# A change to a kernel

A Trainium2 kernel in Tile for eight cores. Each change is traced through the code before it is run; then its result is given, and at the end why.

## The inputs

From the reference program:

~~~python
kernel_name = 'mk_vit_tower_postln_d1_tok_img2048_r4_3fd0f7'
~~~

The reference program's inputs, by name, type and shape, before any split over the cores:

~~~text
x: bfloat16 [16, 256, 64, 2]
L0_tok_log_dt: bfloat16 [256]
L0_tok_log_w_real: bfloat16 [256, 64]
L0_tok_w_imag: bfloat16 [256, 64]
L0_attn_ln_w: bfloat16 [512]
L0_attn_ln_b: bfloat16 [512]
L0_attn_W_in: bfloat16 [512, 1536]
L0_attn_W_out: bfloat16 [512, 512]
L0_ffn_w1: bfloat16 [2048, 512]
L0_ffn_g1: bfloat16 [512]
L0_ffn_w2: bfloat16 [2048, 512]
L0_ffn_g2: bfloat16 [512]
L0_ffn_w3: bfloat16 [512, 2048]
L0_ffn_g3: bfloat16 [2048]
~~~

## The kernel

This version passes the check below.

~~~python
import math
import numpy as np
import concourse.tile as tile
from concourse import bass, mybir
from concourse.libnrt import PhysicalAddress, get_dma_mask_from_physical, logical_to_physical_core_id
F32 = mybir.dt.float32
BF16 = mybir.dt.bfloat16
F16 = mybir.dt.float16
I16 = mybir.dt.int16
Act = mybir.ActivationFunctionType
Alu = mybir.AluOpType
AX = mybir.AxisListType
GROUPS = [list(range(8))]
ALL = ("core_a", "core_b", "hbm")
MAGIC = float(1.5 * 2**23)
HALF = 1536.0
TWO_PI = 6.283185
def input_shard_spec():
    return {
        "x": (None, ALL, None, None),
        "L0_tok_log_dt": (ALL,),
        "L0_tok_log_w_real": (ALL, None),
        "L0_tok_w_imag": (ALL, None),
        "L0_ffn_w1": (ALL, None),
        "L0_ffn_w2": (ALL, None),
        "L0_ffn_w3": (None, ALL),
    }
def _rope_tables():
    d = np.arange(128) % 32
    inv = np.where(d < 16, 10000.0 ** (-(2.0 * (d // 2)) / 16.0), 0.0)
    ang = inv[:, None] * np.arange(256)[None, :]
    return np.concatenate([np.cos(ang), np.sin(ang)], 1).astype(np.float32)
def _const_blob(bf):
    eye = np.eye(128, dtype=np.float32)
    rot = np.zeros((128, 128), np.float32)
    swap = np.zeros((128, 128), np.float32)
    for f in range(128):
        swap[f ^ 1, f] = 1.0
        if f % 32 < 16:
            if f % 2 == 0:
                rot[f + 1, f] = -1.0
            else:
                rot[f - 1, f] = 1.0
    cols = [eye, 2.0 * eye, -eye, rot, swap, np.ones((128, 128), np.float32), _rope_tables()]
    blob = np.concatenate(cols, 1).astype(bf)
    idh = np.eye(128).astype(np.float16).view(np.uint16).view(bf)
    idh2 = (2.0 * np.eye(128)).astype(np.float16).view(np.uint16).view(bf)
    return np.concatenate([blob, idh, idh2], 1)
def _block_diag(bf):
    m = np.zeros((98, 32, 128), np.float32)
    for r in range(3):
        for h in range(32):
            m[32 * r + h, h] = np.arange(128)
    m[96:] = 1.0
    return m.astype(bf)
def _small_consts():
    sm = np.zeros((128, 48), np.float32)
    sm[0::2, 0] = 1.0
    sm[1::2, 0] = -1.0
    sm[:, 1] = -0.5
    sm[:, 2] = 0.5
    sm[:, 4:8] = 128.0 * np.arange(4)
    sm[:, 8:12] = np.arange(4)
    sm[:32, 16:48] = np.eye(32)
    return sm
def kernel(tc: tile.TileContext, ins: dict, outs: list) -> None:
    import ml_dtypes
    from contextlib import ExitStack
    nc = tc.nc
    out = outs[0]
    V, S, P, T = nc.vector, nc.scalar, nc.gpsimd, nc.tensor
    bf = ml_dtypes.bfloat16
    cblob = nc.inline_tensor(_const_blob(bf))
    cbd = nc.inline_tensor(_block_diag(bf))
    csm = nc.inline_tensor(_small_consts())
    phase = np.zeros((2, 2, 128), np.float32)
    phase[0, 1, :] = 192.0
    phase[1, 1, 0::2] = 0.25
    cph = nc.inline_tensor(phase.astype(bf))
    with ExitStack() as ctx:
        const = ctx.enter_context(tc.sbuf_pool(name="const", bufs=1))
        wts = ctx.enter_context(tc.sbuf_pool(name="wts", bufs=1))
        small_p = ctx.enter_context(tc.sbuf_pool(name="small", bufs=1))
        blob = const.tile([128, 6 * 128 + 512 + 256], BF16, name="blob")
        ident, ident2, nident, rot, swap, ones = (blob[:, i * 128 : (i + 1) * 128] for i in range(6))
        rope = [blob[:, 768:1024], blob[:, 1024:1280]]
        idh = blob[:, 1280:1408].bitcast(F16)
        idh2 = blob[:, 1408:1536].bitcast(F16)
        sm = const.tile([128, 48], F32, name="sm")
        mhalf = sm[:, 1:2]
        phalf = sm[:, 2:3]
        wtmp = ExitStack()
        wp = wtmp.enter_context(tc.sbuf_pool(name="wtmp", bufs=1, side="right"))
        ssm = ExitStack()
        sp = ssm.enter_context(tc.sbuf_pool(name="ssm", bufs=1))
        psa = ssm.enter_context(tc.psum_pool(name="psA", bufs=1))
        ldh = sp.tile([96, 1], BF16, name="ldh")
        prm = sp.tile([96, 2, 64], BF16, name="prm")
        bd = sp.tile([98, 32, 128], BF16, name="bd")
        L = sp.tile([98, 2, 64, 2], BF16, name="L")
        xc = sp.tile([128, 4, 128], BF16, name="xc")
        wraw = wp.tile([128, 3, 1024], BF16, name="wraw")
        wabs = wp.tile([128, 1024], BF16, name="wabs")
        w16 = wp.tile([128, 3, 1024], F16, name="w16")
        wT = wp.tile([128, 3, 1024], BF16, name="wT")
        onesf = wp.tile([128, 128], F32, name="onesf")
        thrice = lambda ap: ap.unsqueeze(0).to_broadcast([3, 32, ap.shape[-1]])
        nc.scalar.dma_start(out=ldh[:], in_=thrice(ins["L0_tok_log_dt"][:].unsqueeze(1)))
        nc.sync.dma_start(out=prm[:, 1, :], in_=thrice(ins["L0_tok_w_imag"][:, :]))
        nc.sync.dma_start(out=prm[:, 0, :], in_=thrice(ins["L0_tok_log_w_real"][:, :]))
        nc.gpsimd.dma_start(out=sm[:], in_=csm[:])
        nc.gpsimd.dma_start(out=L[96:98, :, :, :].rearrange("k e n p -> k e (n p)"), in_=cph[:])
        P.memset(onesf[:], 1.0)
        nc.sync.dma_start(out=bd[:, 0:16], in_=cbd[:, 0:16])
        nc.sync.dma_start(out=bd[:, 16:32], in_=cbd[:, 16:32])
        nc.sync.dma_start(out=xc[:].rearrange("q t j -> q t j"),
                          in_=ins["x"][:, :, :, :].rearrange("(t c) h n p -> (c h) t (n p)", t=4))
        nc.sync.dma_start(out=blob[:], in_=cblob[:])
        for k, (nm, j) in enumerate((("L0_ffn_w1", 2), ("L0_ffn_w2", 2), ("L0_ffn_w3", 4))):
            nc.sync.dma_start(out=wraw[:, k, :].rearrange("p (j d) -> p j d", j=j),
                              in_=ins[nm][:, :].rearrange("(j p) d -> p j d", p=128))
        winr = wp.tile([128, 4, 1536], BF16, name="winr")
        win = wts.tile([128, 4, 1536], BF16, name="win")
        wout = wts.tile([128, 4, 512], BF16, name="wout")
        lnwb = const.tile([128, 2, 4], BF16, name="lnwb")
        lnwbf = const.tile([128, 2, 4], F32, name="lnwbf")
        g12 = const.tile([128, 2, 512], BF16, name="g12")
        g3 = const.tile([128, 2048], BF16, name="g3")
        nc.sync.dma_start(out=winr[:], in_=ins["L0_attn_W_in"][:, :].rearrange("(a p) f -> p a f", p=128))
        nc.sync.dma_start(out=lnwb[:, 0, :], in_=ins["L0_attn_ln_w"][:].rearrange("(a p) -> p a", p=128))
        nc.sync.dma_start(out=lnwb[:, 1, :], in_=ins["L0_attn_ln_b"][:].rearrange("(a p) -> p a", p=128))
        nc.sync.dma_start(out=wout[:], in_=ins["L0_attn_W_out"][:, :].rearrange("(a p) f -> p a f", p=128))
        dth = sp.tile([96, 1], F32, name="dth")
        q4 = sp.tile([96, 4, 64], F32, name="q4")
        S.activation(dth[:], ldh[:], Act.Exp)
        S.activation(q4[:, 2, :], prm[:, 0, :], Act.Exp)
        tn = sp.tile([96, 2, 64], F32, name="tn")
        V.tensor_scalar(tn[:, 0, :], prm[:, 1, :], dth[:, 0:1], 1.0 / (2 * math.pi), op0=Alu.mult, op1=Alu.mult)
        V.tensor_scalar(tn[:, 1, :], tn[:, 0, :], MAGIC, -MAGIC, op0=Alu.add, op1=Alu.add)
        V.tensor_scalar(q4[:, 0, :], q4[:, 2, :], dth[:, 0:1], None, op0=Alu.mult)
        V.tensor_tensor(q4[:, 1, :], tn[:, 0, :], tn[:, 1, :], op=Alu.subtract)
        q4d = sp.tile([32, 4, 64, 2], F32, name="q4d")
        P.tensor_copy(q4[:, 3, :], prm[:, 1, :])
        P.tensor_copy(q4d[:], q4[0:32].unsqueeze(3).to_broadcast([32, 4, 64, 2]))
        hi = sp.tile([96, 2, 64], BF16, name="hi")
        r1 = sp.tile([96, 2, 64], F32, name="r1")
        mid = sp.tile([96, 2, 64], BF16, name="mid")
        r2 = sp.tile([96, 2, 64], F32, name="r2")
        V.tensor_copy(hi[:], q4[:, 0:2, :])
        V.tensor_tensor(r1[:], q4[:, 0:2, :], hi[:], op=Alu.subtract)
        V.tensor_copy(mid[:], r1[:])
        V.tensor_tensor(r2[:], r1[:], mid[:], op=Alu.subtract)
        for r, src in enumerate((hi, r1, r2)):
            rs = slice(32 * r, 32 * r + 32)
            V.tensor_copy(L[rs], src[rs].unsqueeze(3).to_broadcast([32, 2, 64, 2]))
        pb = psa.tile([128, 4, 32], F32, name="pb", tag="tr", bufs=2)
        for k in range(4):
            T.transpose(pb[:, k, :], q4d[:, k].rearrange("h n p -> h (n p)"), sm[:32, 16:48])
        b4 = sp.tile([128, 4, 32], F32, name="b4")
        V.tensor_copy(b4[:], pb[:])
        arn, tr_, wrn, wi = (b4[:, k, :] for k in range(4))
        eA = sp.tile([128, 32], F32, name="eA")
        th = sp.tile([128, 32], F32, name="th")
        am = sp.tile([128, 4, 32], F32, name="am")
        pmag = sp.tile([128, 4, 32], F32, name="pmag")
        inner = lambda ap: ap.unsqueeze(1).to_broadcast([128, 4, 32])
        P.tensor_tensor(am[:], inner(arn), sm[:, 4:8].unsqueeze(2).to_broadcast([128, 4, 32]), op=Alu.mult)
        with tc.high_priority():
            S.activation(eA[:], arn, Act.Exp, scale=-1.0)
            last_exp = S.activation(pmag[:], am[:], Act.Exp, scale=-1.0)
        sh = sp.tile([128, 32], F32, name="sh")
        sth = sp.tile([128, 32], F32, name="sth")
        t128 = sp.tile([128, 2, 32], F32, name="t128")
        V.tensor_scalar(t128[:, 0, :], tr_, 128.0, None, op0=Alu.mult)
        V.tensor_scalar(t128[:, 1, :], t128[:, 0, :], MAGIC, -MAGIC, op0=Alu.add, op1=Alu.add)
        V.tensor_tensor(t128[:, 0, :], t128[:, 0, :], t128[:, 1, :], op=Alu.subtract)
        ya = sp.tile([128, 2, 4, 32], F32, name="ya")
        V.tensor_tensor(ya[:, 0], inner(t128[:, 0, :]), sm[:, 8:12].unsqueeze(2).to_broadcast([128, 4, 32]), op=Alu.mult)
        V.tensor_scalar(ya[:, 1], ya[:, 0], 192.0, None, op0=Alu.add)
        V.tensor_scalar(ya[:, 0], ya[:, 0], 192.25, None, op0=Alu.add)
        pcs = sp.tile([128, 2, 4, 32], F32, name="pcs")
        sn = sp.tile([128, 32, 128], F16, name="sn")
        with tc.issue_after(last_exp.ins):
            S.activation(th[:], arn, Act.Tanh, scale=-0.5)
            S.activation(sh[:], tr_, Act.Sin, scale=TWO_PI / 2)
            S.activation(sth[:], tr_, Act.Sin, scale=TWO_PI)
            S.activation(pcs[:].rearrange("p k a h -> p (k a h)"),
                         ya[:].rearrange("p k a h -> p (k a h)").bitcast(I16)[:, 0::2], Act.Sin, scale=TWO_PI / 65536)
            for q in range(8):
                pe = psa.tile([128, 512], F32, name="pe", tag="pe", bufs=4)
                T.matmul(pe[:], lhsT=L[:, 1].rearrange("k n p -> k (n p)"),
                         rhs=bd[:, 4 * q : 4 * q + 4, :].rearrange("k h b -> k (h b)"), start=True, stop=True)
                last_sin = S.activation(sn[:, 4 * q : 4 * q + 4, :].rearrange("p h b -> p (h b)"),
                                        pe[:].bitcast(I16)[:, 0::2], Act.Sin, scale=TWO_PI / 65536)
        t12 = sp.tile([128, 2, 16, 32], F16, name="t12")
        pt = psa.tile([128, 512], BF16, name="pt", tag="tr", bufs=2)
        for t in range(4):
            T.transpose(pt[:, t * 128 : (t + 1) * 128], xc[:, t, :], ident)
        flat = lambda ap: ap.rearrange("p c h -> p (c h)")
        t1n = sp.tile([128, 512], BF16, name="t1n")
        V.tensor_copy(t1n[:], pt[:])
        P.tensor_copy(flat(t12[:, 0]), t1n[:])
        pt2 = psa.tile([128, 512], F32, name="pt2", tag="tr", bufs=2)
        T.matmul(pt2[:], lhsT=swap, rhs=t1n[:], start=True, stop=True)
        V.tensor_copy(flat(t12[:, 1]), pt2[:])
        G = sp.tile([128, 8, 32], F32, name="G")
        Er, Ei, Gr, Gi, D, tm, tm2, em1 = (G[:, i, :] for i in range(8))
        P.tensor_tensor(D, wrn, wrn, op=Alu.mult)
        P.tensor_tensor(tm2, wi, wi, op=Alu.mult)
        P.tensor_tensor(D, D, tm2, op=Alu.add)
        V.reciprocal(D, D)
        V.scalar_tensor_tensor(em1, eA[:], 1.0, th[:], op0=Alu.add, op1=Alu.mult)
        V.scalar_tensor_tensor(tm, sh[:], 2.0, sh[:], op0=Alu.mult, op1=Alu.mult)
        V.tensor_tensor(Ei, eA[:], sth[:], op=Alu.mult)
        V.tensor_tensor(tm, tm, eA[:], op=Alu.mult)
        V.tensor_tensor(Gr, Ei, wi, op=Alu.mult)
        V.tensor_tensor(Er, em1, tm, op=Alu.subtract)
        V.tensor_tensor(Gi, Ei, wrn, op=Alu.mult)
        V.tensor_tensor(tm, Er, wrn, op=Alu.mult)
        V.tensor_tensor(tm2, Er, wi, op=Alu.mult)
        V.tensor_tensor(Gr, Gr, tm, op=Alu.subtract)
        V.tensor_tensor(Gi, Gi, tm2, op=Alu.add)
        V.scalar_tensor_tensor(Gr, Gr, 2.0, D, op0=Alu.mult, op1=Alu.mult)
        V.scalar_tensor_tensor(Gi, Gi, -2.0, D, op0=Alu.mult, op1=Alu.mult)
        P.tensor_tensor(pcs[:], pcs[:], pmag[:].unsqueeze(1).to_broadcast([128, 2, 4, 32]), op=Alu.mult)
        Wc = sp.tile([128, 2, 4, 32], F32, name="Wc")
        tw = sp.tile([128, 2, 4, 32], F32, name="tw")
        Wb = sp.tile([128, 2, 4, 32], F16, name="Wb")
        Grb, Gib = inner(Gr), inner(Gi)
        P.tensor_tensor(Wc[:, 1], pcs[:, 1], Grb, op=Alu.mult)
        V.tensor_tensor(tw[:, 1], pcs[:, 0], Gib, op=Alu.mult)
        V.tensor_tensor(Wc[:, 0], pcs[:, 0], Grb, op=Alu.mult)
        V.tensor_tensor(tw[:, 0], pcs[:, 1], Gib, op=Alu.mult)
        V.scalar_tensor_tensor(Wb[:, 1], Wc[:, 1], -1.0, tw[:, 1], op0=Alu.mult, op1=Alu.subtract)
        V.tensor_tensor(Wc[:, 0], Wc[:, 0], tw[:, 0], op=Alu.subtract)
        V.tensor_scalar(Wb[:, 0], Wc[:, 0], sm[:, 0:1], None, op0=Alu.mult)
        Z = sp.tile([128, 2, 4, 16, 32], F16, name="Z")
        for a in range(4):
            for w in (1, 0):
                (P if w and a < 2 else V).tensor_tensor(
                    Z[:, w, a], t12[:, w], Wb[:, w, a, :].unsqueeze(1).to_broadcast([128, 16, 32]), op=Alu.mult)
        E = sp.tile([128, 32, 128], F16, name="E")
        mag = sp.tile([128, 32, 128], F16, name="mag")
        send = sp.tile([128, 16, 4, 32], F16, name="send")
        for q in range(8):
            hs = slice(4 * q, 4 * q + 4)
            pm = psa.tile([128, 512], F32, name="pm", tag="pe", bufs=4)
            last_pm = T.matmul(pm[:], lhsT=L[:, 0].rearrange("k n p -> k (n p)"),
                     rhs=bd[:, hs, :].rearrange("k h b -> k (h b)"), start=True, stop=True)
            with tc.issue_after(last_sin.ins):
                last_mag = S.activation(mag[:, hs, :].rearrange("p h b -> p (h b)"), pm[:], Act.Exp, scale=-1.0)
            V.tensor_tensor(E[:, hs, :], sn[:, hs, :], mag[:, hs, :], op=Alu.mult)
        for q in range(8):
            tag, bufs = (("px", 2), ("px", 2), ("pe", 4), ("pe", 4), ("pe", 4), ("pe", 4), ("tr", 2), ("tr", 2))[q]
            px = psa.tile([128, 4, 4, 16], F32, name="px", tag=tag, bufs=bufs)
            for hh in range(4):
                h = 4 * q + hh
                for w in range(2):
                    with tc.issue_after(last_pm.ins):
                        T.matmul(px[:, hh].rearrange("p a c -> p (a c)"), lhsT=E[:, h, :],
                                 rhs=Z[:, w, :, :, h].rearrange("p a c -> p (a c)"), start=w == 0, stop=w == 1,
                                 skip_group_check=True)
            o_, i_ = send[:, :, :, 4 * q : 4 * q + 4], px[:].rearrange("p h a c -> p c a h")
            if q in (2, 4, 5, 7):
                with tc.issue_after(last_mag.ins):
                    last_acopy = S.copy(o_, i_)
            else:
                last_send = V.tensor_copy(o_, i_)
        xg = wts.tile([128, 8, 256], F16, name="xg")
        with tc.collective(replica_groups=GROUPS, shared_outs=[xg[:]], sems=1) as cc:
            (recv,) = cc.sems
            inc = cc.remote_dma_broadcast_einops(
                xg[:], send[:].rearrange("p (s c) a h -> p s (c a h)", s=8), remote_sem=recv,
                rearrange="R P S F -> S P R F")
            cc.wait_inc(recv, inc, acquire=[xg[:]])
        ssm.close()
        wsum = wp.tile([128, 3], F32, name="wsum")
        wall = wp.tile([128, 8, 3], F32, name="wall")
        with tc.issue_after(last_send.ins):
            V.tensor_copy(lnwbf[:], lnwb[:])
            for a in range(4):
                V.tensor_scalar(win[:, a, :], winr[:, a, :], lnwbf[:, 0, a : a + 1], None, op0=Alu.mult)
            V.tensor_reduce(wsum[:, 2:3], wraw[:, 2, :], axis=AX.X, op=Alu.add, apply_absolute_value=True)
        with tc.issue_after(last_acopy.ins):
            for k in range(2):
                last_abs = S.activation(wabs[:], wraw[:, k, :], Act.Abs, accum_out=wsum[:, k : k + 1])
        with tc.collective(replica_groups=GROUPS, shared_outs=[wall[:]], sems=1) as cc:
            (recv,) = cc.sems
            inc = cc.remote_dma_broadcast_einops(wall[:], wsum[:], remote_sem=recv, repeat="R p f -> S p R f")
            cc.wait_inc(recv, inc, acquire=[wall[:]])
        nc.sync.dma_start(out=g12[:, 0, :], in_=ins["L0_ffn_g1"][:].unsqueeze(0).to_broadcast([128, 512]))
        nc.sync.dma_start(out=g12[:, 1, :], in_=ins["L0_ffn_g2"][:].unsqueeze(0).to_broadcast([128, 512]))
        nc.sync.dma_start(out=g3[:], in_=ins["L0_ffn_g3"][:].unsqueeze(0).to_broadcast([128, 2048]))
        xv = xg[:].rearrange("p r (c a h) -> p c a r h", c=2, a=4)
        qz = ctx.enter_context(tc.sbuf_pool(name="qz", bufs=2, reuse_waits="tile"))
        att = ExitStack()
        ap_ = att.enter_context(tc.sbuf_pool(name="att", bufs=1, reuse_waits="tile"))
        aw = att.enter_context(tc.sbuf_pool(name="attw", bufs=2, reuse_waits="tile"))
        psb = ctx.enter_context(tc.psum_pool(name="psB", bufs=1, reuse_waits="tile"))
        spares = []
        def bank(shape, dt, name):
            if spares:
                spares.append(spares.pop(0))
                n = math.prod(shape[1:])
                dims = " ".join(f"d{i}" for i in range(1, len(shape)))
                sizes = {f"d{i}": shape[i] for i in range(1, len(shape))}
                return spares[-1][:].bitcast(dt)[:, 0:n].rearrange(f"p ({dims}) -> p {dims}", **sizes)
            return psb.tile(shape, dt, name=name, tag="bank", bufs=8)
        qr = ap_.tile([128, 4, 512], BF16, name="qr")
        vt = ap_.tile([128, 8, 2, 4, 33], BF16, name="vt")
        P.memset(vt[:, :, :, :, 32:33], 1.0)
        def x2_into(ps, tt_i, stop):
            for a in range(4):
                T.matmul(ps[:, a * 128 : (a + 1) * 128], lhsT=xc_[:, a, tt_i * 128 : tt_i * 128 + 128],
                         rhs=idh2, start=(a == 0), stop=stop and a == 3, skip_group_check=True)
        def rstd_of(dst, var, eps, n=1):
            V.tensor_scalar(dst, var, eps, None, op0=Alu.add)
            P.tensor_tensor(dst, dst, mhalf if n == 1 else mhalf.to_broadcast([128, n]), op=Alu.pow)
        brow = ap_.tile([1, 1536], BF16, name="brow")
        pbrs = {}
        def bias_row(j):
            pbrs[j] = bank([128, 512], F32, "pbr")
            for a in range(4):
                T.matmul(pbrs[j][0:1, :], lhsT=lnwb[:, 1, a : a + 1], rhs=winr[:, a, j * 512 : j * 512 + 512],
                         start=a == 0, stop=a == 3)
        for j in range(2):
            bias_row(j)
            with tc.issue_after(last_abs.ins):
                S.copy(brow[:, j * 512 : j * 512 + 512], pbrs.pop(j)[0:1, :])
        pos_ = lambda ap: ap.rearrange("p (c r h) -> p c r h", c=2, r=8)
        pmu = bank([128, 512], F32, "pmu")
        for a in range(4):
            last_mu = T.matmul(pmu[:], lhsT=ones, rhs=xv[:, :, a], start=a == 0, stop=a == 3)
        with tc.issue_after(last_mu.ins):
            bias_row(2)
        mu = ap_.tile([128, 512], F16, name="mu")
        S.activation(mu[:], pmu[:], Act.Copy, scale=1.0 / 512)
        xc_ = ap_.tile([128, 4, 512], F16, name="xcen")
        wall3 = wts.tile([128, 8, 3, 1024], BF16, name="wall3")
        sq = wall3[:, 0, 0:2, :].rearrange("p k (e f) -> p (k e) f", e=2)
        for a in range(4):
            V.tensor_tensor(pos_(xc_[:, a, :]), xv[:, :, a], pos_(mu[:]), op=Alu.subtract)
            last_sq = S.activation(sq[:, a, :], xc_[:, a, :], Act.Square)
        wtot = wp.tile([128, 3], F32, name="wtot")
        smean = small_p.tile([128, 3], F32, name="smean")
        thr = small_p.tile([128, 2, 3], F32, name="thr")
        def weight_scale():
            V.tensor_reduce(wtot[:], wall[:].rearrange("p r k -> p k r"), axis=AX.X, op=Alu.add)
            ps_s = bank([128, 3], F32, "ps_s")
            T.matmul(ps_s[:], lhsT=onesf[:], rhs=wtot[:], start=True, stop=True)
            V.tensor_scalar(smean[:], ps_s[:], 1.0 / (2048 * 512), None, op0=Alu.mult)
            V.tensor_scalar(thr[:, 0, :], smean[:], 1e-8, 2.0 * math.atanh(0.5), op0=Alu.add, op1=Alu.mult)
            V.reciprocal(thr[:, 1, :], thr[:, 0, :])
            with tc.issue_after(last_sq.ins):
                S.copy(brow[:, 1024:1536], pbrs.pop(2)[0:1, :])
        lnp = small_p.tile([128, 2, 3], F32, name="lnp")
        warm = small_p.tile([128, 1], F32, name="warm")
        atn = small_p.tile([128, 3], F32, name="atn")
        def atanh_scale():
            S.activation(lnp[:, 0, :], smean[:], Act.Ln, bias=1.0, scale=1.0)
            S.activation(lnp[:, 1, :], smean[:], Act.Ln, bias=1.0, scale=-1.0)
            S.activation(warm[:], lnp[:, 0, 0:1], Act.Exp)
            with tc.issue_after(order["diag"].ins):
                V.tensor_tensor(atn[:], lnp[:, 0, :], lnp[:, 1, :], op=Alu.subtract)
        w1T, w2T = (wall3[:, :, k, :].rearrange("p r (a f) -> p r a f", a=4) for k in range(2))
        w3T = wall3[:, :, 2, :].rearrange("p r (a f) -> p r a f", a=2)
        kk = ap_.tile([128, 4, 512], BF16, name="kk")
        tabs = ap_.tile([128, 2, 512], BF16, name="tabs")
        veps = ap_.tile([128, 4], F32, name="veps")
        diag = ap_.tile([128, 2, 4, 128], F16, name="diag")
        srow = ap_.tile([1, 512], BF16, name="srow")
        rt = ap_.tile([128, 4], F32, name="rt")
        two = lambda ap: ap.rearrange("p (b s) -> p b s", b=2)
        order = {}
        def variance():
            pvar = bank([128, 4], F32, "pvar")
            for i in range(4):
                for a in range(4):
                    T.matmul(pvar[:, i : i + 1], lhsT=sq[:, a, i * 128 : i * 128 + 128], rhs=ones[:, 0:1], start=a == 0,
                             stop=a == 3, skip_group_check=True)
            order["veps"] = V.tensor_scalar(veps[:], pvar[:], 1.0 / 512, 1e-5, op0=Alu.mult, op1=Alu.add)
            P.tensor_tensor(rt[:], veps[:], mhalf.to_broadcast([128, 4]), op=Alu.pow)
        def diagonals():
            with tc.issue_after(order["w16"].ins):
                V.tensor_tensor(veps[:], veps[:], rt[:], op=Alu.mult)
                for k, src in enumerate((rt, veps)):
                    for i in range(4):
                        order["diag"] = V.tensor_scalar(diag[:, k, i, :], idh, src[:, i : i + 1], None, op0=Alu.mult)
        def spread_rstd():
            prs = bank([128, 512], F32, "prs")
            T.matmul(prs[:], lhsT=ones, rhs=diag[:, 0].rearrange("p i t -> p (i t)"), start=True, stop=True)
            for k in range(2):
                order["tabs"] = V.tensor_tensor(two(tabs[:, k, :]), rope[k].unsqueeze(1).to_broadcast([128, 2, 256]), two(prs[:]),
                                op=Alu.mult)
        def std_row():
            pst = bank([128, 512], F32, "pst")
            T.matmul(pst[0:1, :], lhsT=ones[:, 0:1], rhs=diag[:, 1].rearrange("p i t -> p (i t)"), start=True, stop=True)
            order["srow"] = S.copy(srow[:], pst[0:1, :])
        raw = {}
        def qk_tile(f, part):
            if part < 2:
                raw["k", f] = bank([128, 512], F32, "pq")
            pq = raw["k", f]
            for a in ((0, 1, 2, 3), (0, 1), (2, 3))[part]:
                T.matmul(pq[:], lhsT=win[:, a, f * 128 : (f + 1) * 128], rhs=xc_[:, a, :], start=a == 0, stop=False)
        def qk_bias(f):
            pq = raw.pop(("k", f))
            T.matmul(pq[:], lhsT=brow[:, f * 128 : f * 128 + 128], rhs=srow[:], start=False, stop=True)
            q0 = aw.tile([128, 512], BF16, name="q0", bufs=3)
            S.copy(q0[:], pq[:])
            return lambda: qk_rot(f, q0)
        def qk_rot(f, q0):
            pr = bank([128, 512], F32, "pr")
            T.matmul(pr[:], lhsT=rot, rhs=q0[:], start=True, stop=True)
            q1 = aw.tile([128, 512], BF16, name="q1")
            q2 = aw.tile([128, 512], BF16, name="q2")
            (V if f in (4, 0, 3) else P).tensor_tensor(two(q2[:]), two(q0[:]), two(tabs[:, 0, :]), op=Alu.mult)
            V.tensor_tensor(two(q1[:]), two(pr[:]), two(tabs[:, 1, :]), op=Alu.mult)
            V.tensor_tensor((kk if f >= 4 else qr)[:, f % 4, :], q1[:], q2[:], op=Alu.add)
        ctxq = ap_.tile([128, 8, 2, 128], BF16, name="ctxq")
        sc = 1.0 / math.sqrt(32.0)
        def ternary(k):
            with tc.issue_after(order["tabs" if k else "veps"].ins):
                V.tensor_scalar(w16[:, k, :], wraw[:, k, :], thr[:, 1, k : k + 1], HALF, op0=Alu.mult, op1=Alu.add)
                order["w16"] = V.tensor_scalar(w16[:, k, :], w16[:, k, :], HALF - 1.0, HALF + 1.0, op0=Alu.max, op1=Alu.min)
        def ternary_turn(k):
            pw = bank([128, 1024], F16, "pw")
            nj, na = (2, 4) if k < 2 else (4, 2)
            for a in range(na):
                for j in range(nj):
                    T.transpose(pw[:, (a * nj + j) * 128 : (a * nj + j + 1) * 128],
                                w16[:, k, (j * na + a) * 128 : (j * na + a + 1) * 128], idh)
            S.activation(wT[:, k, :], pw[:], Act.Copy, bias=-HALF)
        pTs = {}
        recs = ap_.tile([128, 8, 2, 4, 1], F32, name="recs")
        keep = lambda name, shape, dt: [[qz.tile(shape, dt, name=f"{name}{w}_{i}", bufs=1) for w in range(2)] for i in range(4)]
        hg_all, xt_all = keep("hg", [128, 512], F32), keep("xt", [128, 4, 128], BF16)
        def scores(ps, kv, qv, start, stop):
            for kc in range(2):
                for h in range(4):
                    hs = slice(32 * h, 32 * h + 32)
                    T.matmul(ps[h][:, kc, :], lhsT=kv[hs, kc * 128 : kc * 128 + 128], rhs=qv[hs, :], start=start, stop=stop,
                             skip_group_check=True)
        def stage_exp(u):
            b, g = divmod(u, 4)
            ps = [bank([128, 2, 256], F32, f"ps{h}") for h in range(4)]
            scores(ps, kk[:, g, b * 256 : b * 256 + 256], qr[:, g, b * 256 : b * 256 + 256], True, True)
            pTs[u] = []
            for h in range(4):
                p_ = aw.tile([128, 2, 256], BF16, name="pT", bufs=10)
                S.activation(p_[:], ps[h][:], Act.Exp, scale=sc)
                pTs[u].append(p_)
        def shifted(j):
            kqj = aw.tile([128, 2, 256], BF16, name="kqj")
            V.tensor_copy(kqj[:, 0, :], kk[:].rearrange("p g (b k) -> p (g b) k", b=2)[:, bass.ds(j, 1), :].rearrange("p o k -> p (o k)"))
            V.tensor_copy(kqj[:, 1, :], qr[:].rearrange("p g (b q) -> p (g b) q", b=2)[:, bass.ds(j, 1), :].rearrange("p o q -> p (o q)"))
            kj, qj = kqj[:, 0, :], kqj[:, 1, :]
            vj = vt[:, bass.ds(j, 1)].rearrange("p o k h d -> p (o k) h d")
            cj = ctxq[:, bass.ds(j, 1)].rearrange("p o c f -> p (o c) f")
            mx = aw.tile([128, 2, 4], BF16, name="mx")
            ps1 = [bank([128, 2, 256], F32, f"ps1{h}") for h in range(4)]
            scores(ps1, qj, kj, True, True)
            for h in range(4):
                V.tensor_reduce(mx[:, :, h], ps1[h][:], axis=AX.X, op=Alu.max)
            ps2 = [bank([128, 2, 256], F32, f"ps2{h}") for h in range(4)]
            pT = []
            for h in range(4):
                hs = slice(32 * h, 32 * h + 32)
                for kc in range(2):
                    T.matmul(ps2[h][:, kc, :], lhsT=kj[hs, kc * 128 : kc * 128 + 128], rhs=qj[hs, :], start=True, stop=False,
                             skip_group_check=True)
                    for qc in range(2):
                        T.matmul(ps2[h][:, kc, qc * 128 : qc * 128 + 128], lhsT=mx[:, qc, h : h + 1].to_broadcast([128, 128]),
                                 rhs=nident, start=False, stop=True, skip_group_check=True)
                p_ = aw.tile([128, 2, 256], BF16, name="pT", bufs=10)
                S.activation(p_[:], ps2[h][:], Act.Exp, scale=sc)
                pT.append(p_)
            for qc in range(2):
                rec = aw.tile([128, 4, 1], F32, name="rec")
                context(pT, qc, vj, cj[:, qc, :], rec[:])
        def stage_ctx(u, qc):
            b, g = divmod(u, 4)
            context(pTs[u], qc, vt[:, 2 * g + b], ctxq[:, 2 * g + b, qc, :], recs[:, u, qc])
        def context(pT, qc, v, dst, rec):
            pc = bank([128, 4, 33], F32, "pc")
            for h in range(4):
                for kc in range(2):
                    T.matmul(pc[:, h, :], lhsT=pT[h][:, kc, qc * 128 : qc * 128 + 128], rhs=v[:, kc, h, :],
                             start=kc == 0, stop=kc == 1, skip_group_check=True)
            V.reciprocal(rec, pc[:, :, 32:33])
            V.tensor_tensor(dst.rearrange("p (h d) -> p h d", h=4), pc[:, :, 0:32], rec.to_broadcast([128, 4, 32]),
                            op=Alu.mult)
        h1 = wts.tile([128, 4, 512], F32, name="h1")
        mv1 = small_p.tile([128, 4, 4], F32, name="mv1")
        scal = small_p.tile([128, 4, 40], F32, name="scal")
        state = [dict() for _ in range(4)]
        cTs, pos = {}, {}
        def project(i):
            pt_ = bank([128, 512], BF16, "ptc")
            for g in range(4):
                T.transpose(pt_[:, g * 128 : g * 128 + 128], ctxq[:, 2 * g + i // 2, i % 2, :], ident)
            cT = aw.tile([128, 512], BF16, name="cT")
            S.copy(cT[:], pt_[:])
            cTs[i] = cT
        col_of = lambda i: lambda j, n=1: scal[:, i, j : j + n]
        def residual(i):
            po = bank([128, 512], F32, "po")
            x2_into(po, i, False)
            for g in range(4):
                T.matmul(po[:], lhsT=cTs[i][:, g * 128 : g * 128 + 128], rhs=wout[:, g, :], start=False, stop=g == 3,
                         skip_group_check=True)
            pos[i] = po
            st = aw.tile([128, 6], F32, name="st2")
            V.bn_stats(st[:], po[:])
            V.bn_aggr(mv1[:, i, 0:2], st[:])
            rstd_of(mv1[:, i, 2:3], mv1[:, i, 1:2], 1e-5)
        def norm(i):
            V.scalar_tensor_tensor(mv1[:, i, 3:4], mv1[:, i, 0:1], -1.0, mv1[:, i, 2:3], op0=Alu.mult, op1=Alu.mult)
            S.activation(h1[:, i, :], pos[i][:], Act.Identity, bias=mv1[:, i, 3:4], scale=mv1[:, i, 2:3])
            col = col_of(i)
            V.tensor_scalar(col(0), mv1[:, i, 1:2], mv1[:, i, 2:3], mv1[:, i, 2:3], op0=Alu.mult, op1=Alu.mult)
            V.tensor_scalar(col(0), col(0), 1e-8, 1e-8, op0=Alu.add, op1=Alu.mult)
            P.tensor_tensor(col(0), col(0), phalf, op=Alu.pow)
        def gains(i):
            for w in range(2):
                (V if i < 1 or w and i < 2 else P).tensor_tensor(hg_all[i][w][:], h1[:, i, :], g12[:, w, :], op=Alu.mult)
        def gains_after(i):
            with tc.issue_after(zpow[0].ins):
                gains(i)
        def steps(i):
            col = col_of(i)
            for w in range(2):
                V.tensor_reduce(col(2 + w), hg_all[i][w][:], axis=AX.X, op=Alu.max, apply_absolute_value=True)
            V.tensor_scalar(col(4, 2), col(2, 2), col(0), 1.0 / 127.0, op0=Alu.max, op1=Alu.mult)
            V.reciprocal(col(8, 2), col(4, 2))
        def dequant(i):
            col = col_of(i)
            V.reciprocal(col(1), col(0))
            V.tensor_scalar(col(10, 2), col(4, 2), col(1), 0.5e-4, op0=Alu.mult, op1=Alu.mult)
            V.tensor_tensor(col(10, 2), col(10, 2), atn[:, 0:2], op=Alu.mult)
            V.tensor_tensor(col(22), col(11), col(11), op=Alu.mult)
            V.reciprocal(col(23), col(22))
            V.tensor_scalar(col(23), col(23), 1e-16, None, op0=Alu.mult)
        def quant_x2(i):
            col = col_of(i)
            xqT = []
            for w in range(2):
                xq = qz.tile([128, 512], F16, name=f"xq{w}", bufs=1)
                V.tensor_scalar(xq[:], hg_all[i][w][:], col(8 + w), HALF, op0=Alu.mult, op1=Alu.add)
                pt = bank([128, 512], F16, "ptq")
                for a in range(4):
                    T.transpose(pt[:, a * 128 : a * 128 + 128], xq[:, a * 128 : a * 128 + 128], idh)
                xt = xt_all[i][w]
                S.activation(xt[:].rearrange("p a t -> p (a t)"), pt[:], Act.Copy, bias=-HALF)
                xqT.append(xt)
            state[i].update(col=col, xqT=xqT)
        hhs, hg3s, hqs = {}, {}, {}
        def up(i, n):
            up_mm(i, n)
            up_post(i, n)
        pabs = {}
        def up_mm(i, n):
            xqT = state[i]["xqT"]
            pab = pabs.setdefault((i, n), [])
            for w, wt in enumerate((w1T, w2T)):
                if len(pab) < 2:
                    pab.append(bank([128, 512], F32, f"pu{w}"))
                for a in range(4):
                    T.matmul(pab[w][:], lhsT=xqT[w][:, a, :], rhs=wt[:, 2 * n : 2 * n + 2, a, :], start=a == 0, stop=a == 3)
        late = []
        def flush_max():
            while late:
                dst, src = late.pop(0)
                V.tensor_reduce(dst, src, axis=AX.X, op=Alu.max, apply_absolute_value=True)
        def up_post(i, n):
            if n == 0:
                hhs[i] = fw1.tile([128, 2048], BF16, name="hh")
                hg3s[i] = fw1.tile([128, 2048], BF16, name="hg3")
            col, hh, hg3, pab = state[i]["col"], hhs[i], hg3s[i], pabs[i, n]
            ns = slice(n * 512, n * 512 + 512)
            sl = fw1.tile([128, 512], F32, name="sl", bufs=3)
            S.activation(sl[:], pab[0][:], Act.Silu, scale=col(10))
            V.tensor_tensor(hh[:, ns], sl[:], pab[1][:], op=Alu.mult)
            junk = fw1.tile([128, 512], BF16, name="junk", bufs=1)
            S.activation(junk[:], hh[:, ns], Act.Square, accum_out=col(12 + n))
            (V if n == 3 else P).tensor_tensor(hg3[:, ns], hh[:, ns], g3[:, ns], op=Alu.mult)
            flush_max()
            late.append((col(16 + n), hg3[:, ns]))
        def v_tile(i, part):
            if part < 2:
                raw["v", i] = bank([128, 512], F32, "pv")
            pv = raw["v", i]
            for a in ((0, 1, 2, 3), (0, 1), (2, 3))[part]:
                T.matmul(pv[:], lhsT=xc_[:, a, i * 128 : (i + 1) * 128], rhs=win[:, a, 1024:1536], start=a == 0, stop=False)
        def v_bias(i):
            pv = raw.pop(("v", i))
            T.matmul(pv[:], lhsT=srow[:, i * 128 : i * 128 + 128], rhs=brow[:, 1024:1536], start=False, stop=True)
            S.activation(vt[:, i // 2 :: 2, i % 2, :, 0:32], pv[:].rearrange("p (g h d) -> p g h d", g=4, d=32),
                         Act.Copy, scale=rt[:, i : i + 1])
        rots = {}
        step = {
            "V": v_tile,
            "K": qk_tile,
            "k": lambda i, n: rots.update({i: qk_bias(i)}),
            "v": lambda i, n: v_bias(i),
            "L": lambda i, n: variance(),
            "w": lambda i, n: weight_scale(),
            "s": lambda i, n: std_row(),
            "a": lambda i, n: atanh_scale(),
            "D": lambda i, n: diagonals(),
            "l": lambda i, n: spread_rstd(),
            "R": lambda i, n: rots.pop(i)(),
            "q": lambda i, n: ternary(i),
            "W": lambda i, n: ternary_turn(i),
            "S": lambda i, n: stage_exp(i),
            "C": stage_ctx,
            "P": lambda i, n: project(i),
            "B": lambda i, n: residual(i),
            "H": lambda i, n: norm(i),
            "G": lambda i, n: gains(i),
            "X": lambda i, n: steps(i),
            "E": lambda i, n: dequant(i),
            "Q": lambda i, n: quant_x2(i),
            "M": up_mm,
            "A": up_post,
            "U": up,
        }
        def run(plan):
            for p in plan.split():
                step[p[0]](int(p[1]), int(p[2]))
        run("K40 w00 L00 K00 q00 D00 a00 V00 l00 V11 s00 V12 q10 K51 k40 k00 K52 R40 v00 R00 W00 v10 k50 q20 W10 K10 k10 W20 S00")
        with tc.collective(replica_groups=GROUPS, shared_outs=[wall3[:]], sems=1) as cc:
            d = wall3[:].rearrange("p r k f -> p r (k f)")
            inc = cc.remote_dma_broadcast_einops(d, wT[:].rearrange("p k f -> p (k f)"), remote_sem=cc.sems[0],
                                                 repeat="R p f -> S p R f")
            cc.wait_inc(cc.sems[0], inc, acquire=[wall3[:]])
        wtmp.close()
        fw1 = ctx.enter_context(tc.sbuf_pool(name="fw1", bufs=2, side="right", reuse_waits="tile"))
        run("R50 R10 C00 K60 k60 K20 k20 S10 C01 R60 R20 C10 K70 k70 C11 K30 k30 S20 R70 R30 C20 V20 v20 C21 S30 V30 v30 C30")
        run("C31 S40 P00 B00 C40 C41 P10 S50 H00 G00 C50 B10 C51 S60 X00 Q00 C60 C61 S70 M00 H10 E00 C70 C71")
        okel = small_p.tile([128, 64], BF16, name="okel")
        oks = small_p.tile([128, 64], BF16, name="oks")
        flag = small_p.tile([128, 2], F32, name="flag")
        flagi = small_p.tile([128, 1], mybir.dt.int32, name="flagi")
        rall = recs[:].rearrange("p u c h o -> p (u c h o)")
        V.tensor_scalar(oks[:], rall, math.exp(60.0), None, op0=Alu.is_le)
        V.scalar_tensor_tensor(okel[:], rall, math.exp(-60.0), oks[:], op0=Alu.is_ge, op1=Alu.mult)
        pk = bank([128, 64], F32, "pk")
        T.matmul(pk[:], lhsT=ones, rhs=okel[:], start=True, stop=True)
        V.tensor_reduce(flag[:, 0:1], pk[:], axis=AX.X, op=Alu.add)
        V.tensor_scalar(flagi[:], flag[:, 0:1], 8192.0, None, op0=Alu.not_equal)
        run("G10 X10 Q10 E10 M01")
        redo = nc.values_load(flagi[0:1, 0:1])
        with tc.If(redo != 0):
            spares.extend([bank([128, 512], F32, f"spare{i}") for i in range(4)])
            with tc.For_i(0, 8) as j:
                shifted(j)
            run("P00 B00 H00 G00 X00 Q00 P10 B10 H10 G10 X10 Q10 M00 E00 E10 M01")
            spares.clear()
        run("A00 P20 A01 P30 M02 B20 A02 B30")
        att.close()
        fw = ctx.enter_context(tc.sbuf_pool(name="ffw", bufs=2, reuse_waits="tile"))
        og = ctx.enter_context(tc.sbuf_pool(name="og", bufs=1))
        oall = og.tile([128, 8, 4, 512], BF16, name="oall")
        outv = out[:, :, :].rearrange("(r c) (k p) d -> p r (c k) d", r=8, k=2)
        zpow = {}
        def scales(i):
            col, hg3 = state[i]["col"], hg3s[i]
            flush_max()
            V.tensor_reduce(col(20), col(12, 4), axis=AX.X, op=Alu.add)
            V.scalar_tensor_tensor(col(24), col(20), 1e-8 / 2048, col(23), op0=Alu.mult, op1=Alu.add)
            zpow[i] = P.tensor_tensor(col(24), col(24), phalf, op=Alu.pow)
            V.tensor_reduce(col(21), col(16, 4), axis=AX.X, op=Alu.max)
            V.tensor_scalar(col(25), col(21), col(24), 1.0 / 127.0, op0=Alu.max, op1=Alu.mult)
            V.reciprocal(col(27), col(25))
            hq = fw.tile([128, 2048], F16, name="hq")
            hqs[i] = (hq, fw.tile([128, 16, 128], BF16, name="hqT", bufs=3))
            for u in range(2):
                V.tensor_scalar(hq[:, 1024 * u : 1024 * u + 1024], hg3[:, 1024 * u : 1024 * u + 1024], col(27), HALF,
                                op0=Alu.mult, op1=Alu.add)
            V.reciprocal(col(26), col(24))
            V.tensor_scalar(col(28), col(25), col(26), 0.5e-4, op0=Alu.mult, op1=Alu.mult)
            V.tensor_tensor(col(28), col(28), atn[:, 2:3], op=Alu.mult)
        def scales_now(i):
            flush_max()
            with tc.high_priority():
                scales(i)
        def turn(i, u):
            hq, hqT = hqs[i]
            pt = bank([128, 1024], F16, "pth")
            for k in range(8):
                T.transpose(pt[:, k * 128 : k * 128 + 128], hq[:, (8 * u + k) * 128 : (8 * u + k + 1) * 128], idh)
            dst = hqT[:, 8 * u : 8 * u + 8, :].rearrange("p k t -> p (k t)")
            S.activation(dst, pt[:], Act.Copy, bias=-HALF)
        pys = {}
        def to_first(cc, i, zo):
            for arm in tc.SwitchCoreId([mybir.EngineType.Pool, mybir.EngineType.SP], n=512):
                rank = arm.logical % 8
                dst = logical_to_physical_core_id(arm.logical - rank, arm.node_id_4, trn_type="TRN2")
                free = get_dma_mask_from_physical(arm.pa.phys, dst)
                engines = [e for e in range(16) if free >> e & 1]
                pa = PhysicalAddress.from_phys(dst)
                if rank:
                    cc.remote_dma(oall[:, rank, i, :], zo[:], remote_sem=cc.sems[i], pid=pa.pnc, routing_id=arm.pa.rid,
                                  dma_engine_mask=sum(1 << e for e in engines[:8]))
                else:
                    nc.sync.dma_start(out=outv[:, 0, i, :], in_=zo[:])
                    cc.wait_inc(cc.sems[i], 56, acquire=[oall[:, 1:8, i, :]])
                    nc.sync.dma_start(out=outv[:, 1:8, i, :], in_=oall[:, 1:8, i, :])
        def down(i, u):
            col, hqT = col_of(i), hqs[i][1]
            w = 256 if i == 3 else 512
            halves = [slice(a, a + w) for a in range(0, 512, w)]
            if u == 0:
                pys[i] = [bank([128, w], F32, f"py{n}") for n in range(len(halves))]
            else:
                z = fw.tile([128, 512], F32, name="z")
                stz = fw.tile([128, 2, 6], F32, name="stz")
            for n, hs in enumerate(halves):
                py = pys[i][n]
                for k in range(8 * u, 8 * u + 8):
                    T.matmul(py[:], lhsT=hqT[:, k, :], rhs=w3T[:, k // 2, k % 2, hs], start=k == 0, stop=k == 15)
                if u:
                    V.scalar_tensor_tensor(z[:, hs], py[:], col(28), h1[:, i, hs], op0=Alu.mult, op1=Alu.add)
                    V.bn_stats(stz[:, n, :], z[:, hs])
            if u == 0:
                return
            V.bn_aggr(col(35, 2), stz[:, 0 : len(halves), :].rearrange("p n s -> p (n s)"))
            rstd_of(col(37), col(36), 1e-5)
            zo = fw.tile([128, 512], BF16, name="zo")
            V.tensor_scalar(zo[:], z[:], col(35), col(37), op0=Alu.subtract, op1=Alu.mult)
            if i < 1:
                inc = cc.remote_dma_broadcast_einops(oall[:, :, i, :], zo[:], remote_sem=cc.sems[i],
                                                     repeat="R p f -> S p R f")
                cc.wait_inc(cc.sems[i], inc, acquire=[oall[:, :, i, :]])
                nc.sync.dma_start(out=outv[:, :, i, :], in_=oall[:, :, i, :])
            else:
                to_first(cc, i, zo)
        step.update({"G": lambda i, n: gains_after(i), "Z": lambda i, n: scales_now(i), "T": turn, "Y": down})
        run("M03 H20 A03 M10 Z00 A10 G20 M11 H30 T00 A11 X20 T01 M12 A12 Q20 G30 M13 A13 E20 X30 E30 Z10")
        with tc.collective(replica_groups=GROUPS, shared_outs=[oall[:, :, i, :] for i in range(4)], sems=4) as cc:
            run("Y00 Y01 Q30 U20 T10 T11 U21 U22 U23 Z20 Y10 U30 T20 T21 U31 U32 U33 Z30 Y11 Y20 T30 Y21 T31 Y30 Y31")
~~~

## The check

Each version is built for the chip and then run in the instruction-level simulator with its race detector on. The run must end, and the outputs must be finite and agree with the reference within bounds. A version can fail by a data race, a semaphore race, a deadlock, NaN or inf, wrong values, a read of memory that it has not written, or a refusal by the build. The simulator fills memory that was never written with NaN and refuses most reads of bytes that still belong to an earlier tile. Tile gives a tile its slot at its first write; tiles of one tag take their slots in the order in which the code first writes them, while other ready work may be reordered; a deadlock over slots is found when the kernel is built. The race detector takes semaphore waits and drains, with what follows from them, as order. Queue order serves between TensorE's matmuls and transposes, except in the row-tile case below; on another engine it does not order a compute instruction's write after an earlier compute instruction's read, whatever the distance. It also counts as data races, when nothing orders them, two engines on one PSUM bank and 32-partition quadrant, reads included; two matmuls from different row tiles of one tiling mode into one bank and quadrant; and two Pool instructions in which different Q7 cores both read or both write the same 16 partitions, the cores being counted from each operand's start partition. A wait on an engine's compute instruction covers its earlier compute instructions. Most reads of SBUF or PSUM bytes last written under another tensor's name are refused, padding included.

## Change 1, to the kernel above

~~~diff
--- before.py
+++ after.py
@@ -447,7 +447,7 @@
             scores(ps, kk[:, g, b * 256 : b * 256 + 256], qr[:, g, b * 256 : b * 256 + 256], True, True)
             pTs[u] = []
             for h in range(4):
-                p_ = aw.tile([128, 2, 256], BF16, name="pT", bufs=10)
+                p_ = aw.tile([128, 2, 256], BF16, name="pT", bufs=16)
                 S.activation(p_[:], ps[h][:], Act.Exp, scale=sc)
                 pTs[u].append(p_)
         def shifted(j):
@@ -472,7 +472,7 @@
                     for qc in range(2):
                         T.matmul(ps2[h][:, kc, qc * 128 : qc * 128 + 128], lhsT=mx[:, qc, h : h + 1].to_broadcast([128, 128]),
                                  rhs=nident, start=False, stop=True, skip_group_check=True)
-                p_ = aw.tile([128, 2, 256], BF16, name="pT", bufs=10)
+                p_ = aw.tile([128, 2, 256], BF16, name="pT", bufs=16)
                 S.activation(p_[:], ps2[h][:], Act.Exp, scale=sc)
                 pT.append(p_)
             for qc in range(2):
@@ -636,8 +636,8 @@
             cc.wait_inc(cc.sems[0], inc, acquire=[wall3[:]])
         wtmp.close()
         fw1 = ctx.enter_context(tc.sbuf_pool(name="fw1", bufs=2, side="right", reuse_waits="tile"))
-        run("R50 R10 C00 K60 k60 K20 k20 S10 C01 R60 R20 C10 K70 k70 C11 K30 k30 S20 R70 R30 C20 V20 v20 C21 S30 V30 v30 C30")
-        run("C31 S40 P00 B00 C40 C41 P10 S50 H00 G00 C50 B10 C51 S60 X00 Q00 C60 C61 S70 M00 H10 E00 C70 C71")
+        run("R50 R10 C00 K60 k60 S40 C01 K20 k20 S10 R60 V20 C10 R20 C11 S50 K70 v20 k70 C40 K30 k30 S20 R70 C41 R30 V30 v30 C20 C21")
+        run("S30 C50 C51 C30 S60 C31 P00 B00 P10 S70 C60 H00 G00 C61 B10 C70 X00 H10 C71 Q00")
         okel = small_p.tile([128, 64], BF16, name="okel")
         oks = small_p.tile([128, 64], BF16, name="oks")
         flag = small_p.tile([128, 2], F32, name="flag")
@@ -648,8 +648,10 @@
         pk = bank([128, 64], F32, "pk")
         T.matmul(pk[:], lhsT=ones, rhs=okel[:], start=True, stop=True)
         V.tensor_reduce(flag[:, 0:1], pk[:], axis=AX.X, op=Alu.add)
-        V.tensor_scalar(flagi[:], flag[:, 0:1], 8192.0, None, op0=Alu.not_equal)
-        run("G10 X10 Q10 E10 M01")
+        checked = V.tensor_scalar(flagi[:], flag[:, 0:1], 8192.0, None, op0=Alu.not_equal)
+        run("M00 E00")
+        with tc.issue_after(checked.ins):
+            run("G10 X10 M01 Q10 E10")
         redo = nc.values_load(flagi[0:1, 0:1])
         with tc.If(redo != 0):
             spares.extend([bank([128, 512], F32, f"spare{i}") for i in range(4)])
~~~

### Trace

1. The hunks, in order.
 - `stage_exp`: tag `pT` of pool `attw` goes from 10 to 16 slots, each [128, 2, 256] BF16 = 1024 B.
 - `shifted`: the same tag, the same count.
 - The two plans after the weight broadcast are reordered. S40, C40, S50 and C41 move forward. V20, v20, V30, v30 and the P/B/H/G/X/Q steps change place. M00 and E00 leave the second plan.
 - After the check of `rall`, `checked` names the `flagi` write, `run("M00 E00")` follows, and G10 X10 M01 Q10 E10 run under `tc.issue_after(checked.ins)`.

2. Space for `pT`: growth is 6 × 1024 = 6144 B per partition, and it coexists with the right-side pool `wtmp`.
 - const: 3072 + 192 + 32 + 32 + 2048 + 4096 = 9472.
 - wts: 12288 + 4096 + 4096 + 49152 + 8192 = 77824.
 - small, with small tiles rounded to 32 B: about 1184.
 - qz: 16384 + 8192 + 2048 = 26624.
 - att: 4096 + 4224 + 3072 + 1024 + 4096 + 4096 + 2048 + 32 + 2048 + 1024 + 32 + 4096 + 256 = 30144.
 - attw: 3072 + 2048 + 2048 + 16384 + 2048 + 2048 + about 192 = 27840.
 - The left side is 173088. `wtmp` holds 6144 + 2048 + 6144 + 6144 + 512 + 12288 + about 160 = 33440.
 - The sum is 206528 against about 208 KiB, the usable size the Trainium skill's SBUF page gives. It fits with about 6,300 B to spare. `fw1` (8192 + 8192 + 6144 + 1024 = 23552) replaces `wtmp` later and is smaller.

3. Live `pT` slots under the new order. S00 gives 4 and S40 gives 8. C01 frees u=0, and S10 restores 8. C11 frees u=1, and S50 gives 8 (u=4 and 5). S20 comes before C41, so 4, 5 and 2 are live: 12. C41 and C21 leave u=5, and S30 makes 8. The peak of 12 exceeds the old 10 but not 16, so the new count covers it.

4. Does each S step find its keys and queries? `stage_exp(u)` reads `kk[:, g, ...]` and `qr[:, g, ...]` with `b, g = divmod(u, 4)`.
 - S40 is b=1, g=0: written by R40 and R00 in the first plan.
 - S10 and S50 are g=1: R50 and R10 come first in the new plan.
 - S20 is g=2: R60 and R20 precede it.
 - S30 is g=3: R70 and R30 precede it.
 - S60 (g=2) and S70 (g=3) come later still. All the needed rotations are traced earlier.

5. Does each C step find its values? `stage_ctx` passes `vt[:, 2 * g + b]`, and `context` runs `rhs=v[:, kc, h, :]` for kc 0 and 1. The writer is `v_bias(i)`: `S.activation(vt[:, i // 2 :: 2, i % 2, :, 0:32], ...)`.
 - i=0 writes even first indices with kc=0, and i=1 writes even indices with kc=1. Both run in the first plan (v00, v10), so C00 and C10 are served.
 - i=2 writes odd indices 1, 3, 5, 7 with kc=0. i=3 writes the same odd indices with kc=1.
 - C40 is u=4: b=1, g=0, so v = `vt[:, 1]`. It needs v20 for kc=0 and v30 for kc=1.

6. The positions in the new plan are "... K70 v20 k70 C40 K30 k30 S20 R70 C41 R30 V30 v30 C20 C21". v20 precedes C40, but V30 and v30 come after both C40 and C41. Could v30 have run before? The first plan holds only V00, V11, V12, v00 and v10, and no other line calls `v_tile(3, ...)` or `v_bias(3)`. The only earlier write on that region is `P.memset(vt[:, :, :, :, 32:33], 1.0)`, which fills column 32 alone. So `vt[:, 1, 1, h, 0:32]` has no writer before C40.

7. Could the scheduler put the v30 write ahead of C40's read? The dependency is taken from trace order: the read is traced first and the write second, so the later `S.activation` waits for the earlier matmuls. The order is fixed in the wrong direction. At C40 with h=0, kc=1 the matmul takes 33 columns of `rhs`, of which 32 were never written under the name `vt`. `vt` has its slot from the memset, so allocation does not object. The bytes are either never written or leftovers of the closed `ssm` tiles. Both are an illegal read.

8. The old order had V30 v30 before S40 and C40, so this arises from the reordering alone. C50 and C51 come after v30 and are sound.

9. PSUM banks: V20's bank stays open across C10, R20, C11, S50 (four) and K70, until v20. That is nine uses of eight slots counting its own. The slots of C10, R20 and C11 are released by readers that do not depend on v20, so K70 can take one of them. The first plan keeps K40 open over ps_s, pvar, K00, V00, prs, V11, pst and K51, also nine in a row. No cycle appears.

10. Projection: P00 reads `ctxq[:, 2g, 0, :]`, from C00, C10, C20 and C30, all earlier. P10 needs C01, C11, C21 and C31, also earlier. B00 precedes H00, B10 precedes H10, and G00 comes before X00 and Q00.

11. Tail: `run("M00 E00")` needs `xqT` from Q00 and `col(0)` from H00, both done. `issue_after` adds edges only on the Vector engine to instructions traced after `checked`, so they point forward. M00 and M01 hold 4 banks and the spares 4, which makes 8, as before. M01 sits on TensorE and waits for nothing new.

12. Weighing: space, `pT` slots, banks and the tail close. The finding of steps 5 to 7 holds on every schedule: C40 reads kc=1 values of batch 1 before v30 writes them. The forecast is a refused read of memory not written under `vt`. NaN would be the same fault seen one step later.

Verdict before the run: it reads memory that it has not written, or goes out of bounds (chance of passing: 3 in 100).

### Result

The version read memory that it had not written, or went out of bounds.

~~~text
concourse.bass_interp.WorkerFailure: Worker process crashed during simulation: 1 (exit code 1), 2 (exit code 1), 5 (exit code 1), 6 (exit code 1), 7 (exit code 1), 8 (exit code 1)
Worker 1 raised RuntimeError: Attempt to read data for sbuf tensor vt_432 (id: 58) accessed memory that's potentially conflicting with
- G_241 (line 206, id: 46)
(The other workers' errors are in this exception's `raised`, and on stderr.)
~~~

## Trying a fix

Step 6 found this fault: C40 runs before v30 in the reordered plan. Worker 1's refused `vt_432` (id 58) read meets bytes last held by `G_241` (line 206, id 46), a tile of closed `ssm`. V30 and v30 must therefore precede C40 and C41.

~~~diff
--- before.py
+++ after.py
@@ -637,5 +637,5 @@
         wtmp.close()
         fw1 = ctx.enter_context(tc.sbuf_pool(name="fw1", bufs=2, side="right", reuse_waits="tile"))
-        run("R50 R10 C00 K60 k60 S40 C01 K20 k20 S10 R60 V20 C10 R20 C11 S50 K70 v20 k70 C40 K30 k30 S20 R70 C41 R30 V30 v30 C20 C21")
+        run("R50 R10 C00 K60 k60 S40 C01 K20 k20 S10 R60 V20 C10 R20 C11 S50 K70 v20 k70 V30 v30 C40 K30 k30 S20 R70 C41 R30 C20 C21")
         run("S30 C50 C51 C30 S60 C31 P00 B00 P10 S70 C60 H00 G00 C61 B10 C70 X00 H10 C71 Q00")
         okel = small_p.tile([128, 64], BF16, name="okel")
~~~

Both value writers of the odd `vt` indices now precede C40, the first step to read them. C50, C60 and C70 follow too. V30 opens one bank after k70 and v30 closes it at once, so no bank pile-up forms. The `pT` peak stays at 12 of 16, and no SBUF is added. The remaining risk is a fault in the reordered tail that the stopped run never reached; the traced dependencies there all point backwards. Chance of passing: 90 in 100.

The patched version passed the check.

The pass confirms that reading batch 1's values before v30 was what stopped the run, and that the reordered tail holds in the simulator; the patched version was not run on a chip. The patch cures the fault and keeps the forward moves of S40, C40, S50 and C41. It gives up only the late place of V30 and v30: C40 now waits for v30. The tail had no run of its own.

## Why change 1 failed

The check gives the rule: most reads of SBUF or PSUM bytes last written under another tensor's name are refused. Tile orders a read and a later write by trace order, so no schedule puts v30 first. Before the change, "V30 v30" stood ahead of C40 in the plan, and that alone protected the read.

A chip would be harmed (not run): C40 and C41 would take stale bytes as the values of the second 128 keys of batch 1, in head group 0. The fallback flag would not notice this fault in itself, since `recs` comes from column 32, which the memset filled.

The trace in hindsight. Steps 5 to 7 decided it. Step 7 left open whether the bytes were "either never written or leftovers of the closed `ssm` tiles"; the message settles leftovers. The patched version keeps the 16 slots and the same tail, and its pass supports steps 2, 3, 9 and 11: the pools fit, 16 `pT` slots are enough for the counted peak of 12, and nine bank uses with V20 open make no deadlock.

To carry over. When a plan of stages is reordered, map each stage's indices to the slices it reads and find the stage that writes each slice. Here one `vt` entry needs two writers, v20 and v30, and having one of them early is not enough.
